# A change to a kernel

A Trainium2 kernel in raw Bass. Each change is traced through the code before it is run; then its result is given, and at the end why.

## The inputs

From the reference program:

~~~python
kernel_name = 'mk_conv_seq_d1_conv_nhwc512_0f6552'
_drawn_inputs = setup_inputs
def setup_inputs(seed: int = 0):
    np.random.seed(seed)
    _w = jnp.asarray
    def _rec_inputs():
        import jax
        import jax.numpy as jnp
        _gk = jax.random.key(seed)
        x = -0.0001748 + 1 * jax.random.normal(jax.random.fold_in(_gk, 1), (16, 30, 30, 512), jnp.float32)
        return x
    x = _rec_inputs()
    def _L0_conv_setup():
        import jax, jax.numpy as jnp
        import numpy as np
        D_MODEL = 512
        NUM_HEADS = 8
        BIAS_SIZE = 2 * 30 - 1
        LN_EPS = 1e-05
        def _spatial_bias_matrix(spatial_bias, H, W):
            idx = jnp.arange(H * W)
            hh, ww = (idx // W, idx % W)
            dist = jnp.abs(hh[:, None] - hh[None, :]) + jnp.abs(ww[:, None] - ww[None, :])
            return spatial_bias[:, 0][dist]
        key = jax.random.key(seed)
        ks = jax.random.split(key, 12)
        d = D_MODEL
        s = 1.0 / np.sqrt(d)
        inp = {'x': jax.random.normal(ks[0], (16, 30, 30, d), dtype=jnp.float32), 'wq': jax.random.normal(ks[1], (d, d), dtype=jnp.float32) * s, 'bq': jnp.zeros((d,), jnp.float32), 'wk': jax.random.normal(ks[2], (d, d), dtype=jnp.float32) * s, 'bk': jnp.zeros((d,), jnp.float32), 'wv': jax.random.normal(ks[3], (d, d), dtype=jnp.float32) * s, 'bv': jnp.zeros((d,), jnp.float32), 'wo': jax.random.normal(ks[4], (d, d), dtype=jnp.float32) * s, 'bo': jnp.zeros((d,), jnp.float32), 'ln_gamma': jnp.ones((d,), jnp.float32), 'ln_beta': jnp.zeros((d,), jnp.float32), 'spatial_bias': jax.random.normal(ks[5], (BIAS_SIZE, BIAS_SIZE), dtype=jnp.float32) * 0.02}
        return inp
    _L0_conv_all = _L0_conv_setup()
    _L0_conv_in = {k: v for k, v in _L0_conv_all.items() if k in ('wq', 'bq', 'wk', 'bk', 'wv', 'bv', 'wo', 'bo', 'ln_gamma', 'ln_beta', 'spatial_bias', )}
    del _L0_conv_all
    return {
        "x": x,
        "L0_conv_wq": _L0_conv_in["wq"],
        "L0_conv_bq": _L0_conv_in["bq"],
        "L0_conv_wk": _L0_conv_in["wk"],
        "L0_conv_bk": _L0_conv_in["bk"],
        "L0_conv_wv": _L0_conv_in["wv"],
        "L0_conv_bv": _L0_conv_in["bv"],
        "L0_conv_wo": _L0_conv_in["wo"],
        "L0_conv_bo": _L0_conv_in["bo"],
        "L0_conv_ln_gamma": _L0_conv_in["ln_gamma"],
        "L0_conv_ln_beta": _L0_conv_in["ln_beta"],
        "L0_conv_spatial_bias": _L0_conv_in["spatial_bias"],
    }
def setup_inputs(seed=0):
    import zlib
    import numpy as np
    out = dict(_drawn_inputs(seed))
    spreads = {'L0_conv_bq': (0.0, 0.8),
     'L0_conv_bk': (0.0, 2.0),
     'L0_conv_bv': (0.0, 0.1),
     'L0_conv_bo': (0.0, 0.1),
     'L0_conv_ln_gamma': (1.0, 0.2),
     'L0_conv_ln_beta': (0.0, 0.1)}
    factors = {'L0_conv_spatial_bias': 39.002}
    for name, (base, spread) in spreads.items():
        noise = np.random.default_rng([zlib.crc32(name.encode()), seed]).standard_normal(out[name].shape)
        drawn = base * np.exp(spread * noise) if base else spread * noise
        out[name] = jnp.asarray(drawn.astype(out[name].dtype))
    for name, factor in factors.items():
        out[name] = (out[name] * factor).astype(out[name].dtype)
    return out
~~~

## The kernel

This version passes the check below. Parts that the changes do not touch are left out, as marked.

~~~python
from contextlib import ExitStack
import concourse.bass as bass
from concourse import mybir
F32 = mybir.dt.float32
F32R = mybir.dt.float32r
ALU = mybir.AluOpType
ACT = mybir.ActivationFunctionType
B, GRID, D, HEADS = 16, 30, 512, 8
S = GRID * GRID
DK = D // HEADS
TT = 120
NT = -(-S // TT)
LAST = S - (NT - 1) * TT
HALF = S // 2
QUAD = 32
BLOCKS = -(-HALF // QUAD)
SK = BLOCKS * QUAD
KT = D // 128
PAIRS = HEADS // 2
PER_PAIR = GRID // 2
UNITS = PAIRS * PER_PAIR
PER_GROUP = 5
PAIR_GROUPS = -(-PER_PAIR // PER_GROUP)
GROUPS = PAIRS * PAIR_GROUPS
BIAS = 2 * GRID - 1
WIN = HALF // GRID + 2 * (PER_PAIR - 1)
# ... lines 27 to 30 left out
TERMS = [(0, 0), (0, 1), (1, 0)]
KEY, QUERY = 0, 1
PIECES = [(KEY, 0), (KEY, 1), (QUERY, 0), (QUERY, 1)]
AHEAD = 6
RING = 7
STATS = 4
# ... lines 37 to 62 stand in the diff
X_BLOCKS = XB // QUAD
X_TILES = -(-S // XB)
BANK = {item: n % 2 for n, item in enumerate(SEQUENCE)}
PROLOGUE = [("first_xt", t) for t in range(NT)] + pieces(4) + [value(t) for t in range(NT)] + pieces(5, (0, 1, 2)) + [("bv_wo", 0)]
PROLOGUE_STEPS = {-6: [value(0), value(1), value(2)], -4: [value(3), value(4), value(5)],
                  -2: [value(6), value(7)] + pieces(5, (0, 1, 2)) + [("bv_wo", 0)]}
def bank_of(item):
    if item[0] in ("first_xt", "final"):
        return item[1] % 2
    if item[0] == "bv_wo":
        return 0
    return BANK[item]
def wanted(item, first, last):
    if item[0] == "out":
        return not first
    if item[0] == "value" or item[0] == "piece" and item[1] >= PAIRS:
        return not last
    return True
def background(u, first, last):
    work = [item for item in GAPS.get(u, []) if wanted(item, first, last)]
    if last:
        work += [("final", t) for t in range(NT) if FINAL_UNITS[t] == u]
    return work
def order(first, last):
    return [w for u in range(END) for w in background(u, first, last)]
def evicted(u, first, last):
    items = [item for item in SEQUENCE if EVICT.get(item) == u and wanted(item, first, last)]
    if last:
        items += [("final", t) for t in range(NT) if FINAL_EVICT[t] == u]
    return items
def out_tiles(u, first, last):
    return [w for w in evicted(u, first, last) if w[0] in ("out", "final")]
def in_bank(items, bank):
    return [w for w in items if bank_of(w) == bank]
BANKS = 2
COUNTS = [[len(in_bank(PROLOGUE, bank)), len(in_bank(order(True, False), bank)),
           len(in_bank(order(False, False), bank))] for bank in range(BANKS)]
class Image:
    def __init__(self, b, first=False, last=False):
        self.b, self.first, self.last = b, first, last
        self.units = END if last else UNITS
        self.order = order(first, last)
    def start(self, bank):
        before, in_first, in_middle = COUNTS[bank]
        return before + (0 if self.first else (self.b - 1) * in_middle + in_first)
    def use(self, item):
        bank = bank_of(item)
        return self.start(bank) + in_bank(self.order, bank).index(item)
    def unit(self, u):
        return self.b * UNITS + u
    def pair(self, p):
        return self.b * PAIRS + p
    def group(self, g):
        return self.b * GROUPS + g
    def live(self, u):
# ... lines 118 to 124 stand in the diff
        return evicted(u, self.first, self.last) if u >= 0 else []
    def out_tiles(self, u):
        return [w for w in out_tiles(u, self.first, self.last) if w[0] == "out"] if u >= 0 else []
    def finals(self, u):
        return [w for w in out_tiles(u, self.first, self.last) if w[0] == "final"] if u >= 0 else []
class Prologue:
    b, first, last = -1, True, False
    def use(self, item):
        return in_bank(PROLOGUE, bank_of(item)).index(item)
    def pair(self, p):
        return p - PAIRS
def images(eng, body):
    im = Image(0, first=True)
    for u in range(-AHEAD, UNITS):
        body(im, u)
    for b in range(1, B - 1):
        im = Image(b)
        for u in range(UNITS):
            body(im, u)
    im = Image(B - 1, last=True)
# ... lines 145 to 148 left out
def rows(t):
    return LAST if t == NT - 1 else TT
def group_of_tile(t):
    return min(2 * t + 1, PER_PAIR - 1) // PER_GROUP
def tiles_to(gi):
    return min(NT, -(-(gi + 1) * PER_GROUP * 2 * GRID // TT))
def x_rows(t):
    return min(XB, S - XB * t)
def x_tiles_to(token):
    return -(-token // XB)
def value_rows(t):
    half, j = divmod(t, NT // 2)
    return half, TT * j, min(TT, HALF - TT * j)
def group_units(g):
    return min(PER_GROUP, PER_PAIR - g % PAIR_GROUPS * PER_GROUP)
def attention_layernorm(nc, x, wq, bq, wk, bk, wv, bv, wo, bo, gamma, beta, spatial_bias, out):
    x_t = x.rearrange("b h w d -> b (h w) d")
    out_t = out.rearrange("b h w d -> b (h w) d")
    with ExitStack() as ctx:
        def sb(name, shape, dt=F32):
            return ctx.enter_context(nc.sbuf_tensor(name, shape, dt))
        def sem(name):
            return ctx.enter_context(nc.semaphore(name))
        def dram(name, shape, dt):
            return nc.dram_tensor(name, shape, dt, kind="Internal").ap()
        w_split = dram("w_split", [PAIRS, 128, 2, 2, KT, 128], F32)
        v_dram = dram("v_dram", [2, 2, SK, D], F32)
        bias_grid = dram("bias_grid", [BIAS + 2, BIAS], F32)
        w_sb = sb("w_sb", [128, 2, 2, KT, 128], F32R)
        wv_sb = sb("wv_sb", [128, 2, KT, D], F32R)
        wo_sb = sb("wo_sb", [128, 2, KT, D], F32R)
        window = sb("window", [128, WIN, GRID])
        with nc.sbuf_tensor("last_tokens", [TT, NT, D], F32) as last_tokens:
            pass
        xt = sb("xt", [128, 2, KT, S], F32R)
        values = sb("values", [128, 2, BLOCKS, 128])
        stage = sb("stage", [TT, 2, D])
        q_sb = sb("q_sb", [128, 2, S + 2])
        k_sb = sb("k_sb", [128, 2, S])
# ... lines 188 to 193 stand in the diff
        bo_all = sb("bo_all", [TT, D])
        gamma_all = sb("gamma_all", [TT, D])
        beta_all = sb("beta_all", [TT, D])
        bq_col = sb("bq_col", [128, PAIRS])
        bk_col = sb("bk_col", [128, PAIRS])
        bv_col = sb("bv_col", [128, PAIRS])
# ... lines 200 to 206 left out
        stats = sb("stats", [TT, SLOTS, 6])
        mean_var = sb("mean_var", [TT, SLOTS, 2])
        var_eps = sb("var_eps", [TT, SLOTS])
        rstd = sb("rstd", [TT, SLOTS])
        constants = sb("constants", [TT, 2])
        minus_one = sb("minus_one", [128, 4])
        minus_half, eps_col = constants[:, 0:1], constants[:, 1:2]
        prob_flat = prob[:, :, :, :].rearrange("p r h k -> p (r h k)")
# ... lines 215 to 221 stand in the diff
            return flat_ap[:, at:at + KT * D].rearrange("p (k n) -> p k n", k=KT)
        raw_wk, raw_wq = weight_view(turned_flat, 0), weight_view(turned_flat, KT * D)
        raw_wv, raw_wo = weight_view(prob_flat, 0), weight_view(value_flat, 0)
        chunk = prob_flat[:, KT * D:KT * D + WIN * BIAS]
        wk_split = wo_sb[:, :, :, 0:D - 128]
        wq_split = ctx_flat[:, KT * TT:KT * TT + 2 * KT * (D - 128)].bitcast(F32R).rearrange(
            "p (a k n) -> p a k n", a=2, k=KT)
        bv_wide = ctx_flat[:, 0:KT * TT].rearrange("p (k t) -> p k t", k=KT)
# ... lines 230 to 241 left out
        wq_kept = sem("wq_kept")
# ... lines 243 to 272 left out
        bank_full = [sem(f"bank_full{i}") for i in range(BANKS)]
        bank_free = [sem(f"bank_free{i}") for i in range(BANKS)]
        first_hi = sem("first_hi")
        x_turn = sem("x_turn")
        x_hi = sem("x_hi")
        x_lo = sem("x_lo")
        first_x_in = [sem(f"first_x_in{t}") for t in range(NT)]
# ... lines 280 to 286 stand in the diff
        res_in = [sem(f"res_in{i}") for i in range(SLOTS)]
        last_in = [sem(f"last_in{t}") for t in range(NT)]
        res_bias = sem("res_bias")
        final_bias = sem("final_bias")
        final_hi = sem("final_hi")
        final_lo = sem("final_lo")
# ... lines 293 to 298 left out
        stored = [sem(f"stored{i}") for i in range(SLOTS)]
        block = ctx.enter_context(nc.Block())
        pro = Prologue()
        def first_x(t):
            if t < SLOTS:
                return x_nat[:, t, :]
            at = 2 * KT * D + (t - SLOTS) * D
            return turned_flat[0:TT, at:at + D]
        def y_of(t, final):
# ... lines 308 to 314 stand in the diff
            return slice(half * HALF, (half + 1) * HALF)
        @block.sync
        def _(sp):
            def by_rows(w):
                return w.rearrange("(t p) n -> p t n", p=128)
            sp.dma_start(line_raw, spatial_bias[:, 0:1].rearrange("a b -> b a"),
                         allow_slow_non_contiguous=True).then_inc(line_in, 16)
            sp.dma_start(raw_wk[:, :, 0:128], by_rows(wk)[:, :, 0:128]).then_inc(wk0_raw, 16)
            for t in range(NT):
                sp.dma_start(first_x(t)[0:rows(t), :], x_t[0, t * TT:t * TT + rows(t), :]).then_inc(first_x_in[t], 16)
            for dst, src in ((bk_col, bk), (bq_col, bq), (bv_col, bv)):
                sp.dma_start(dst[:, :], src.rearrange("(t p) -> p t", p=128), allow_slow_non_contiguous=True
                             ).then_inc(columns_in, 16)
            sp.wait_ge(grid_made, 5)
            sp.dma_start(bias_grid, grid).then_inc(grid_kept, 16)
            sp.wait_ge(chunk_cleared, 1)
            sp.wait_ge(grid_kept, 16)
            for a in range(2):
                for r in range(2):
                    row, r0 = 2 * QUAD * a + QUAD * r, 3 + HALF // GRID * r - a
                    lines = bass.AP(tensor=bias_grid.tensor, offset=bias_grid.offset + r0 * BIAS,
                                    ap=[[1, GRID], [1, (WIN - 1) * BIAS + GRID]])
                    sp.dma_start(chunk[row:row + GRID, 0:(WIN - 1) * BIAS + GRID], lines).then_inc(chunk_in, 16)
            sp.wait_ge(pad_cleared, 1)
            for b in range(2):
                for r in range(2):
                    sp.dma_start(v_dram[b, r, HALF:SK, :], stage[0:SK - HALF, 0, :]).then_inc(v_padded, 16)
            def keep_split(kind, first, rest, src, kept):
                sp.wait_ge(lo_done[first], 1)
                for part in range(2):
                    sp.dma_start(w_split[0, :, kind, part, :, :], w_sb[:, kind, part, :, :].bitcast(F32)).then_inc(kept, 16)
                sp.wait_ge(lo_done[rest], 1)
                for p in range(1, PAIRS):
                    for part in range(2):
                        sp.dma_start(w_split[p, :, kind, part, :, :],
                                     src[:, part, :, 128 * p - 128:128 * p].bitcast(F32)).then_inc(kept, 16)
            keep_split(KEY, "wk0", "wk", wk_split, wk_kept)
            sp.dma_start(raw_wo, by_rows(wo)).then_inc(wo_raw, 16)
            def keep_value(im, t):
                half, j, n = value_rows(t)
                sp.wait_ge(v_staged, NT * (im.b + 1) + t + 1)
# ... lines 356 to 362 stand in the diff
                for a in range(4):
# ... lines 364 to 377 stand in the diff
            def store(im, work):
                t, final = work[1], work[0] == "final"
                b = B - 1 if final else im.b - 1
                sp.wait_ge(shifted, out_no(im, work) + 1)
                sp.dma_start(out_t[b, t * TT:t * TT + rows(t), :], y_of(t, final)).then_inc(stored[t % SLOTS], 16)
            def body(im, u):
                for work in im.evicted(u):
                    if work[0] == "value":
# ... lines 386 to 388 left out
                if u < 0:
                    for work in PROLOGUE_STEPS.get(u - 1, []):
                        if work[0] == "value":
                            keep_value(pro, work[1])
                    if u == -5:
                        for dst, src in ((bo_all, bo), (gamma_all, gamma), (beta_all, beta)):
                            sp.dma_start(dst[:, :], src.rearrange("(a d) -> a d", a=1).broadcast_to([TT, D])
                                         ).then_inc(small_in, 16)
                        keep_split(QUERY, "wq0", "wq", wq_split, wq_kept)
# ... lines 398 to 420 stand in the diff
                elif u == X_UNITS[0] + 2:
                    for use in pieces(PAIRS - 1):
                        sp.wait_ge(bank_full[bank_of(use)], im.use(use) + 1)
                    for t in range(NT):
                        sp.dma_start(y_of(t, True), x_t[B - 1, t * TT:t * TT + rows(t), :]).then_inc(last_in[t], 16)
            images(sp, body)
            for i in range(SLOTS):
                sp.wait_ge(stored[i], 16 * (NT // SLOTS) * B)
        @block.tensor
        def _(pe):
            def bank_wait(im, use):
                bank, n = bank_of(use), im.use(use)
                if not known(n):
                    pe.wait_ge(bank_free[bank], n)
            def first_xt(t):
                use = ("first_xt", t)
                bank, tile, n = bank_of(use), first_x(t), rows(t)
                bank_wait(pro, use)
                pe.wait_ge(first_x_in[t], 16)
                for k in range(KT):
                    last = pe.transpose(r_ps[:, bank, k * TT:k * TT + n], tile[0:n, 128 * k:128 * k + 128], ident[0:n, 0:n])
                last.then_inc(bank_full[bank], 1)
            def first_xt_ready(t):
                use = ("first_xt", t)
                pe.wait_ge(bank_free[bank_of(use)], pro.use(use) + 1)
            def piece(im, p, j):
                kind, half = PIECES[j]
                use = ("piece", p, j)
                bank, pair = bank_of(use), im.pair(p)
                bank_wait(im, use)
# ... lines 451 to 458 stand in the diff
                    else:
                        pe.wait_ge(w_in[kind], 16 * pair)
                for k in range(KT):
                    for i, (a, c) in enumerate(TERMS):
                        last = pe.matmul(r_ps[:, bank, 0:HALF], w_sb[:, kind, a, k, :], xt[:, c, k, columns(half)],
                                         start=(k == 0 and i == 0), stop=(k == KT - 1 and i == PARTS - 1))
                last.then_inc(bank_full[bank], 1)
            def value_tile(im, t):
                bank = bank_of(("value", t))
                half, j, n = value_rows(t)
                at = HALF * half + j
                bank_wait(im, ("value", t))
                if im is not pro:
                    pe.wait_ge(x_lo, X_TILES * im.b + x_tiles_to(at + n))
                elif t == 0:
                    pe.wait_ge(lo_done["wv"], 1)
                for k in range(KT):
                    for i, (a, c) in enumerate(TERMS):
                        last = pe.matmul(r_ps[0:n, bank, :], xt[:, a, k, at:at + n], wv_sb[:, c, k, :],
                                         start=(k == 0 and i == 0), stop=(k == KT - 1 and i == PARTS - 1))
                last.then_inc(bank_full[bank], 1)
            def bv_through_wo(im):
                use = ("bv_wo", 0)
                bank = bank_of(use)
                bank_wait(im, use)
                pe.wait_ge(bv_widened, KT)
                pe.wait_ge(wo_raw, 16)
                for k in range(KT):
                    last = pe.matmul(r_ps[0:TT, bank, :], bv_wide[:, k, :], raw_wo[:, k, :], start=(k == 0), stop=(k == KT - 1))
                last.then_inc(bank_full[bank], 1)
            def out_tile(im, work):
                t = work[1]
                bank = bank_of(work)
# ... lines 492 to 494 left out
                else:
                    pe.wait_ge(split_lo, out_no(im, work) + 1)
                for k in range(KT):
                    for i, (a, c) in enumerate(TERMS):
                        last = pe.matmul(r_ps[0:TT, bank, :], ctx_split[:, t % 2, a, k, :], wo_sb[:, c, k, :],
                                         start=(k == 0 and i == 0), stop=(k == PAIRS - 1 and i == PARTS - 1))
                last.then_inc(bank_full[bank], 1)
            def work_on(im, work):
                if work[0] == "first_xt":
                    first_xt(work[1])
                elif work[0] == "piece":
                    piece(im, work[1], work[2])
                elif work[0] == "value":
                    value_tile(im, work[1])
                elif work[0] == "bv_wo":
# ... lines 510 to 512 left out
            def scores(im, u):
                p, v = divmod(u, PER_PAIR)
                unit = im.unit(u)
                if v == 0:
                    of = pro if im.first and u == 0 else im
                    for bank in range(BANKS):
                        mine = pieces(PAIRS if of is pro else p, (3,) if p == 1 else range(4))
                        mine = [of.use(use) + 1 for use in mine if bank_of(use) == bank]
                        if mine:
                            pe.wait_ge(bank_free[bank], mine[-1])
                        elif p == 1:
                            pe.wait_ge(bank_free[bank], im.start(bank))
                if not known(unit, 1):
                    pe.wait_ge(scores_min, 2 * (unit - 1))
                for a in range(2):
                    q0 = GRID * (2 * v + a)
                    for r in range(2):
                        row = 2 * QUAD * a + QUAD * r
                        for head in range(2):
                            d = slice(DK * head, DK * head + DK)
                            last = pe.matmul(s_ps[row:row + QUAD, u % 2, head, 0:HALF], q_sb[d, p % 2, q0:q0 + QUAD],
                                             k_sb[d, p % 2, columns(r)], start=True, stop=True, skip_group_check=True)
                last.then_inc(scores_full, 1)
            def context(im, g):
                p, gi = divmod(g, PAIR_GROUPS)
                n, group = group_units(g), im.group(g)
                pe.wait_ge(turned, im.unit(PER_PAIR * p + PER_GROUP * gi + n))
                if gi == 0:
                    pe.wait_ge(v_in[p % 2], 64 * (PAIRS // 2 * im.b + p // 2 + 1))
                if not known(group):
                    pe.wait_ge(ctx_kept, group)
                for j in range(BLOCKS):
                    for a in range(2):
                        half = slice(2 * QUAD * a, 2 * QUAD * a + 2 * QUAD)
                        for head in range(2):
                            d = slice(DK * head, DK * head + DK)
                            last = pe.matmul(pv_ps[d, a, 0:n * GRID].rearrange("d (u w) -> d u w", u=n),
                                             values[half, p % 2, j, d],
                                             prob_t[half, g % 2, 0:n, head, QUAD * j:QUAD * j + GRID],
# ... lines 552 to 554 left out
            for t in range(NT):
                work_on(pro, ("first_xt", t))
            for work in pieces(4):
                work_on(pro, work)
            pe.wait_ge(q_cleared, 1)
            def body(im, u):
# ... lines 561 to 564 left out
                if u < 0:
                    for work in PROLOGUE_STEPS.get(u, []):
                        work_on(pro, work)
# ... lines 568 to 572 left out
            images(pe, body)
        @block.scalar
        def _(act):
# ... lines 576 to 579 left out
            def next_weights(kind, p):
                act.dma_start(w_sb[:, kind, :, :, :].bitcast(F32), w_split[(p + 1) % PAIRS, :, kind]
                              ).then_inc(w_in[kind], 16)
            def first_hi_of(t):
                m, bank = rows(t), bank_of(("first_xt", t))
                act.wait_ge(bank_full[bank], pro.use(("first_xt", t)) + 1)
                nc.scalar.activation(xt[:, 0, :, t * TT:t * TT + m],
                                     r_ps[:, bank, 0:KT * TT].rearrange("p (k t) -> p k t", k=KT)[:, :, 0:m],
                                     ACT.Copy).then_inc(first_hi, 1)
            def keep_piece(im, p, j):
                kind, half = PIECES[j]
                use = ("piece", p, j)
                bank, pair = bank_of(use), im.pair(p)
                if not known(pair, 1):
                    act.wait_ge(scores_full, PER_PAIR * (pair - 1))
                act.wait_ge(bank_full[bank], im.use(use) + 1)
                dst, bias = (q_sb, bq_col) if kind == QUERY else (k_sb, bk_col)
                nc.scalar.activation(dst[:, p % 2, columns(half)], r_ps[:, bank, 0:HALF], ACT.Identity,
                                     bias=bias[:, p % PAIRS:p % PAIRS + 1]).then_inc(bank_free[bank], 1)
                if half and not (im is pro and p == PAIRS) and not (im.last and p == PAIRS - 1):
                    next_weights(kind, p)
            def stage_value(im, t):
                use = ("value", t)
                bank = bank_of(use)
                half, j, n = value_rows(t)
                if im is pro and t == 0:
                    act.wait_ge(lo_done["wq"], 1)
# ... lines 607 to 627 stand in the diff
                              ).then_inc(v_in[p % 2], 16)
            def exponentials(im, u):
                s = im.unit(u) // 2 % STATS
                for head in range(2):
                    c = u % 2 * 2 + head
                    act.wait_ge(scores_min, 2 * im.unit(u) + head + 1)
                    nc.scalar.activation(prob[:, im.unit(u) % RING, head, 0:HALF], prob[:, im.unit(u) % RING, head, 0:HALF], ACT.Exp,
# ... lines 635 to 640 left out
            def normalise(im, u):
                s = im.unit(u) // 2 % STATS
                act.wait_ge(weight_done, im.unit(u) // 2 + 1)
                for head in range(2):
                    c = u % 2 * 2 + head
                    nc.scalar.activation(prob[:, im.unit(u) % RING, head, 0:HALF], prob[:, im.unit(u) % RING, head, 0:HALF], ACT.Copy,
                                         scale=weight[:, s, c:c + 1]).then_inc(prob_done, 1)
            def keep_context(im, g):
                p, gi = divmod(g, PAIR_GROUPS)
                n, q0 = group_units(g), gi * PER_GROUP * 2 * GRID
                act.wait_ge(pv_full, im.group(g) + 1)
# ... lines 652 to 658 stand in the diff
            def final_split(im, t):
                m = rows(t)
                act.wait_ge(ctx_kept, GROUPS * im.b + GROUPS - PAIR_GROUPS + group_of_tile(t) + 1)
                use = ("final", t - 2) if t >= 2 else ("out", NT - 2 + t)
                act.wait_ge(bank_full[bank_of(use)], im.use(use) + 1)
                nc.scalar.activation(ctx_split[:, t % 2, 0, :, 0:m], ctx_sb[:, :, t * TT:t * TT + m], ACT.Copy
# ... lines 665 to 676 left out
            act.dma_start(raw_wk[:, :, 128:D], by_rows(wk)[:, :, 128:D]).then_inc(wk_raw, 16)
            for t in range(5, NT):
                first_hi_of(t)
            act.dma_start(raw_wq[:, :, 128:D], by_rows(wq)[:, :, 128:D]).then_inc(wq_raw, 16)
# ... lines 681 to 683 left out
            keep_piece(pro, 4, 0)
            act.wait_ge(wk_raw, 16)
            weight_hi("wk", wk_split[:, 0], raw_wk[:, :, 128:D])
            keep_piece(pro, 4, 1)
            act.wait_ge(wq_raw, 16)
            weight_hi("wq", wq_split[:, 0], raw_wq[:, :, 128:D], q_scale)
            act.wait_ge(bq_scaled, 1)
            keep_piece(pro, 4, 2)
            keep_piece(pro, 4, 3)
            def body(im, u):
                for work in im.evicted(u):
                    if work[0] == "piece":
                        keep_piece(im, *work[1:])
                    elif work[0] == "value":
# ... lines 698 to 706 left out
                if u < 0:
# ... lines 708 to 712 left out
                    if u == -5:
                        act.wait_ge(wk_kept, 16 * 2 * PAIRS)
                        next_weights(KEY, 0)
                    if u == -2:
                        act.wait_ge(wq_kept, 16 * 2 * PAIRS)
# ... lines 718 to 722 left out
                if im.first and u == 0:
                    use = ("bv_wo", 0)
                    act.wait_ge(bank_full[bank_of(use)], pro.use(use) + 1)
                    act.wait_ge(lo_done["wo"], 1)
                    for i in range(4):
                        load_values(im, 0, i)
                if u in LOADS and not (im.last and LOADS[u][0] == PAIRS):
                    load_values(im, *LOADS[u])
                for t in range(NT):
                    if im.last and FINAL_UNITS[t] - 1 == u:
                        final_split(im, t)
            images(act, body)
        @block.vector
        def _(dve):
            pitch = grid.ap[0][0]
            centre = (GRID + 1) * BIAS + GRID - 1
            def quadrant(n):
                sh, sw = ((1, 1), (1, -1), (-1, 1), (-1, -1))[n]
                to = bass.AP(tensor=grid.tensor, offset=grid.offset + centre, ap=[[pitch, 1], [sh * BIAS, GRID], [sw, GRID]])
                by_distance = bass.AP(tensor=line_raw.tensor, offset=line_raw.offset, ap=[[pitch, 1], [1, GRID], [1, GRID]])
# ... lines 743 to 748 left out
            def first_lo_of(t):
                use = ("first_xt", t)
                m, bank = rows(t), bank_of(use)
                dve.wait_ge(first_hi, t + 1)
                nc.vector.tensor_tensor(xt[:, 1, :, t * TT:t * TT + m],
                                        r_ps[:, bank, 0:KT * TT].rearrange("p (k t) -> p k t", k=KT)[:, :, 0:m],
                                        xt[:, 0, :, t * TT:t * TT + m].bitcast(F32), ALU.subtract
                                        ).then_inc(bank_free[bank], 1)
# ... lines 757 to 766 stand in the diff
            def biased_scores(im, u):
                unit, v = im.unit(u), u % PER_PAIR
                s, w0 = im.unit(u) // 2 % STATS, WIN - HALF // GRID - 2 * v
                dve.wait_ge(scores_full, unit + 1)
                if not known(unit, RING - 1):
                    dve.wait_ge(turned, unit + 1 - RING)
                for head in range(2):
                    c = u % 2 * 2 + head
                    nc.vector.tensor_tensor_reduce(
                        prob[:, im.unit(u) % RING, head, 0:HALF], s_ps[:, u % 2, head, 0:HALF],
                        window[:, w0:w0 + HALF // GRID, :].rearrange("p a c -> p (a c)"),
                        1.0, BIG, ALU.add, ALU.min, own[:, s, 0, c:c + 1]).then_inc(scores_min, 1)
            def turn(im, u):
                p, v = divmod(u, PER_PAIR)
                g = PAIR_GROUPS * p + v // PER_GROUP
# ... lines 782 to 789 stand in the diff
                                    in_=prob[:, im.unit(u) % RING, :, :].rearrange("p h k -> p (h k)")).then_inc(turned, 1)
            def out_sum(im, work):
                t, final = work[1], work[0] == "final"
                y = y_of(t, final)
                i, m, n = t % SLOTS, rows(t), out_no(im, work) + 1
                bank, use = bank_of(work), im.use(work)
                dve.wait_ge(bank_full[bank], use + 1)
# ... lines 797 to 800 left out
                nc.vector.tensor_tensor(y, r_ps[0:m, bank, :], y, ALU.add).then_inc(bank_free[bank], 1)
                dve.wait_ge(bank_free[bank], use + 1)
# ... lines 803 to 808 left out
            def out_norm(im, work):
                t, n = work[1], out_no(im, work) + 1
                i, m, y = t % SLOTS, rows(t), y_of(t, work[0] == "final")
# ... lines 812 to 815 left out
            def final_split(im, t):
                m, src = rows(t), ctx_sb[:, :, t * TT:t * TT + rows(t)]
# ... lines 818 to 824 left out
            for t in range(NT):
# ... lines 826 to 841 left out
            nc.vector.memset(prob[:, :, :, HALF:SK], 0.0).then_inc(prob_cleared, 1)
            dve.wait_ge(prob_cleared, 1)
            def body(im, u):
# ... lines 845 to 851 left out
                if u < 0:
                    if u == -3:
                        weight_lo("wo", wo_sb[:, 1, :, :], wo_sb[:, 0, :, :], raw_wo)
                    if u == -1:
# ... lines 856 to 858 left out
                        dve.wait_ge(bank_full[bank], pro.use(use) + 1)
                        nc.vector.tensor_tensor(bo_all[:, :], r_ps[0:TT, bank, :], bo_all[:, :], ALU.add
                                                ).then_inc(bank_free[bank], 1)
                        dve.wait_ge(bank_free[bank], pro.use(use) + 1)
# ... lines 863 to 874 left out
        def _(pool):
# ... lines 876 to 883 left out
            nc.gpsimd.memset(q_sb[:, :, S:S + 2], 0.0).then_inc(q_cleared, 1)
            nc.gpsimd.memset(stage[:, :, :], 0.0).then_inc(pad_cleared, 1)
            pool.wait_ge(chunk_in, 64)
            mirrored = bass.AP(tensor=chunk.tensor, offset=chunk.offset + GRID - 1,
# ... lines 888 to 905 left out
            def split_context(im, work):
                t, m, n = work[1], rows(work[1]), out_no(im, work)
                pool.wait_ge(ctx_kept, GROUPS * (im.b - 1) + GROUPS - PAIR_GROUPS + group_of_tile(t) + 1)
                if t >= 2:
                    use = (work[0], t - 2)
                    pool.wait_ge(bank_full[bank_of(use)], im.use(use) + 1)
                src = ctx_sb[:, :, t * TT:t * TT + m]
                nc.gpsimd.tensor_copy(ctx_split[:, t % 2, 0, :, 0:m], src).then_inc(split_hi, 1)
                pool.wait_ge(split_hi, n + 1)
                nc.gpsimd.tensor_tensor(ctx_split[:, t % 2, 1, :, 0:m], src, ctx_split[:, t % 2, 0, :, 0:m].bitcast(F32),
                                        ALU.subtract).then_inc(split_lo, 1)
# ... lines 917 to 923 stand in the diff
                nc.gpsimd.tensor_copy(xt[:, 0, :, XB * t:XB * t + m], turned_x).then_inc(x_hi, 1)
            def x_split_lo(im, t):
                n, m = X_TILES * im.b + t, x_rows(t)
                turned_x = x_turned[:, t % 2, 0:KT * QUAD * -(-m // QUAD)].rearrange("p (k t) -> p k t", k=KT)[:, :, 0:m]
                pool.wait_ge(x_hi, n + 1)
                nc.gpsimd.tensor_tensor(xt[:, 1, :, XB * t:XB * t + m], turned_x,
                                        xt[:, 0, :, XB * t:XB * t + m].bitcast(F32), ALU.subtract).then_inc(x_lo, 1)
            def add_bias(im, work):
# ... lines 932 to 936 left out
                else:
                    pool.wait_ge(res_in[t % SLOTS], 16 * (NT // SLOTS * (im.b - 1) + t // SLOTS + 1))
                    nc.gpsimd.tensor_tensor(y, y, bo_all[0:rows(t), :], ALU.add).then_inc(res_bias, 1)
            def reciprocal_std(im, work):
                t, n = work[1], out_no(im, work) + 1
                i, m = t % SLOTS, rows(t)
# ... lines 943 to 948 left out
            def body(im, u):
# ... lines 950 to 953 left out
                if u < 0:
                    if u == -1:
                        use = ("bv_wo", 0)
                        pool.wait_ge(bank_free[bank_of(use)], pro.use(use) + 1)
                    return
                for work in im.out_tiles(u - 1) + im.finals(u):
                    reciprocal_std(im, work)
                for t in range(X_TILES):
# ... lines 962 to 968 stand in the diff
                        split_context(im, ("out", t))
                    if u == X_UNITS[-1] + t and im.last:
                        add_bias(im, ("final", t))
            images(pool, body)
class Before:
    def __init__(self, im):
        self.b, self.first = im.b - 1, im.b == 1
    def unit(self, u):
        return self.b * UNITS + u
    def pair(self, p):
        return self.b * PAIRS + p
# ... lines 980 to 983 left out
def kernel(**inputs):
# ... lines 985 to 994 left out
    out = nc.dram_tensor("out", (B, GRID, GRID, D), _mybir.dt.float32, kind="ExternalOutput").ap()
# ... lines 996 to 998 left out
~~~

## The check

Each version is built for the chip and then run in the instruction-level simulator with its race detector on. The run must end, and the outputs must be finite and agree with the reference within bounds. A version can fail by a data race, a semaphore race, a deadlock, NaN or inf, wrong values, a read of memory that it has not written, or a refusal by the build. The simulator fills memory that was never written with NaN and refuses most reads of bytes that still belong to an earlier tile.

## Change 1, to the kernel above

~~~diff
--- before.py
+++ after.py
@@ -37,26 +37,27 @@
 SLOTS = 4
 END = UNITS + 10
 PV_UNITS = [6, 10, 16, 20, 26, 30, 36, 40, 46, 50, 56, 60]
-SPLIT_UNITS = [0, 0, 3, 5, 6, 10, 13, 15]
-LOAD_X = [20, 22, 26, 29]
-X_UNITS = [30, 31, 32, 33, 34, 36, 38, 40]
+SPLIT_UNITS = [0, 0, 3, 5, 9, 13, 15, 16]
+LOAD_X = [24, 26, 29, 31, 33, 35, 37, 39]
+X_UNITS = [30, 31, 32, 36, 37, 40, 41, 43]
+STAGE_SLOT = [0, 1, 2, 3, 0, 1, 0, 1]
+STAGES = 4
 LOADS = {5: (1, 0), 7: (1, 1), 9: (1, 2), 11: (1, 3), 21: (2, 0), 23: (2, 1), 25: (2, 2), 27: (2, 3),
-         35: (3, 0), 37: (3, 1), 39: (3, 2), 41: (3, 3), 55: (4, 0), 57: (4, 1), 58: (4, 2), 59: (4, 3)}
+         35: (3, 0), 37: (3, 1), 39: (3, 2), 41: (3, 3), 56: (4, 0), 57: (4, 1), 58: (4, 2), 59: (4, 3)}
 FINAL_UNITS = [54, 54, 58, 58, 60, 62, 62, 64]
 FINAL_EVICT = [57, 57, 61, 61, 62, 64, 65, 66]
-def pv_groups(u, last=False):
-    return [g for g, at in enumerate(PV_UNITS) if (min(at, UNITS) if last else at) == u]
+def pv_groups(u):
+    return [g for g, at in enumerate(PV_UNITS) if at == u]
 def pieces(p, js=range(4)):
     return [("piece", p, j) for j in js]
 def value(t):
     return ("value", t)
 def out(t):
     return ("out", t)
-GAPS = {2: pieces(1, (3,)) + [out(0)], 4: [out(1), out(2)], 8: [out(3)] + pieces(2, (0,)), 12: [out(4)] + pieces(2, (1,)),
-        14: [out(5)] + pieces(2, (2,)), 18: [out(6)] + pieces(2, (3,)), 22: [out(7)] + pieces(3, (0,)),
-        24: pieces(3, (1, 2)), 28: pieces(3, (3,)), 32: [value(0), value(1)], 34: [value(2), value(3)],
-        38: [value(4), value(5)], 42: [value(6)] + pieces(4, (0,)), 44: pieces(4, (1, 2)), 48: pieces(4, (3,)),
-        52: [value(7)] + pieces(5, (0,)), 54: pieces(5, (1,)), 58: pieces(5, (2,))}
+GAPS = {2: [out(0)] + pieces(1, (3,)), 4: [out(1)], 8: [out(2)] + pieces(2, (0,)), 12: [out(3)] + pieces(2, (2,)),
+        14: [out(4), out(5)], 18: pieces(2, (3, 1)), 22: [out(6), out(7)], 24: pieces(3, (0, 2)), 28: pieces(3, (3, 1)),
+        32: [value(0), value(1)], 34: [value(2)], 38: [value(3), value(4)], 42: [value(5), value(6)], 44: pieces(4, (2,)),
+        48: pieces(4, (0, 1)), 52: pieces(4, (3,)) + [value(7)], 54: pieces(5, (0, 1)), 58: pieces(5, (2,))}
 SEQUENCE = [item for u in sorted(GAPS) for item in GAPS[u]]
 EVICT = {item: u + (2 if n and item[0] != "out" else 1) for u in GAPS for n, item in enumerate(GAPS[u])}
 XB = 128
@@ -118,7 +119,7 @@
         return not (self.first and u < 0) and not (self.last and u >= UNITS)
     def groups(self, u):
         before = [] if self.first else [(Before(self), g) for g in pv_groups(u + UNITS)]
-        return before + [(self, g) for g in pv_groups(u, self.last) if u < UNITS or self.last]
+        return before + [(self, g) for g in pv_groups(u) if u < UNITS or self.last]
     def background(self, u):
         return background(u, self.first, self.last)
     def evicted(self, u):
@@ -188,6 +189,8 @@
         prob = sb("prob", [128, RING, 2, SK])
         prob_t = sb("prob_t", [128, 2, PER_GROUP, 2, SK])
         ctx_sb = sb("ctx_sb", [128, PAIRS, S])
+        with nc.sbuf_tensor("x_turned", [128, 2, D], F32) as x_turned:
+            pass
         ctx_split = sb("ctx_split", [128, 2, 2, PAIRS, TT], F32R)
         tokens = sb("tokens", [128, SLOTS, D])
         x_nat = y = tokens
@@ -215,7 +218,7 @@
         turned_flat = prob_t[:, :, :, :, :].rearrange("p s u h k -> p (s u h k)")
         value_flat = values[:, :, :, :].rearrange("p s j d -> p (s j d)")
         ctx_flat = ctx_sb[:, :, :].rearrange("p a s -> p (a s)")
-        x_turned = ctx_flat[:, (PAIRS - 1) * S - 300:(PAIRS - 1) * S - 300 + 2 * D].rearrange("p (i d) -> p i d", i=2)
+        stage_too = ctx_flat[0:TT, (PAIRS - 1) * S - 300:(PAIRS - 1) * S - 300 + 2 * D].rearrange("p (i d) -> p i d", i=2)
         grid = value_flat[0:1, 0:(BIAS + 2) * BIAS]
         line_raw = value_flat[0:1, (BIAS + 2) * BIAS:(BIAS + 3) * BIAS]
         def weight_view(flat_ap, at):
@@ -280,7 +283,7 @@
         x_in = [sem(f"x_in{i}") for i in range(SLOTS)]
         w_in = [sem(f"w_in{i}") for i in range(2)]
         v_staged = sem("v_staged")
-        v_kept = [sem(f"v_kept{i}") for i in range(2)]
+        v_kept = [sem(f"v_kept{i}") for i in range(STAGES)]
         v_in = [sem(f"v_in{i}") for i in range(2)]
         split_hi = sem("split_hi")
         split_lo = sem("split_lo")
@@ -308,7 +311,10 @@
             return last_tokens[0:rows(t), t, :] if final else y[0:rows(t), t % SLOTS, :]
         def staged(im, t):
             n = value_rows(t)[2]
-            return turned_flat[0:n, t * D:t * D + D] if im is pro else stage[0:n, t % 2, :]
+            return turned_flat[0:n, t * D:t * D + D] if im is pro else (
+                stage[0:n, STAGE_SLOT[t], :] if STAGE_SLOT[t] < 2 else stage_too[0:n, STAGE_SLOT[t] - 2, :])
+        def kept_in(i, images):
+            return 16 * STAGE_SLOT.count(i) * images
         def out_no(im, work):
             return NT * (im.b if work[0] == "final" else im.b - 1) + work[1]
         def columns(half):
@@ -356,7 +362,7 @@
                 if im.b > 0:
                     for i in range(2):
                         sp.wait_ge(v_in[i], 64 * PAIRS // 2 * im.b)
-                sp.dma_start(v_dram[(im.b + 1) % 2, half, j:j + n, :], staged(im, t)).then_inc(v_kept[t % 2], 16)
+                sp.dma_start(v_dram[(im.b + 1) % 2, half, j:j + n, :], staged(im, t)).then_inc(v_kept[STAGE_SLOT[t]], 16)
             def exchange(im, x):
                 s = im.unit(x) // 2 % STATS
                 sp.wait_ge(exp_done, 2 * im.unit(x + 2))
@@ -364,14 +370,13 @@
                     c = a ^ 1
                     sp.dma_start(other[QUAD * a:QUAD * a + QUAD, s, :, :], own[QUAD * c:QUAD * c + QUAD, s, :, :]
                                  ).then_inc(exchanged[s], 16)
-            def load_x(b, t):
+            def load_x(b, t, a):
                 n = x_rows(t)
                 blocks, m = -(-n // QUAD), min(QUAD, n)
-                for a in range(128 // QUAD):
-                    part = bass.AP(tensor=x.tensor, offset=x.offset + (b * S + XB * t) * D + QUAD * a,
-                                   ap=[[D, m], [128, KT], [QUAD * D, blocks], [1, QUAD]])
-                    sp.dma_start(x_nat[QUAD * a:QUAD * a + m, t % SLOTS, 0:KT * blocks * QUAD].rearrange(
-                        "p (k b c) -> p k b c", k=KT, b=blocks), part).then_inc(x_in[t % SLOTS], 16)
+                part = bass.AP(tensor=x.tensor, offset=x.offset + (b * S + XB * t) * D + QUAD * a,
+                               ap=[[D, m], [128, KT], [QUAD * D, blocks], [1, QUAD]])
+                sp.dma_start(x_nat[QUAD * a:QUAD * a + m, t % SLOTS, 0:KT * blocks * QUAD].rearrange(
+                    "p (k b c) -> p k b c", k=KT, b=blocks), part).then_inc(x_in[t % SLOTS], 16)
             def load_residual(b, t):
                 sp.dma_start(y[0:rows(t), t % SLOTS, :], x_t[b, t * TT:t * TT + rows(t), :]
                              ).then_inc(res_in[t % SLOTS], 16)
@@ -398,23 +403,24 @@
                     return
                 for work in im.out_tiles(u - 4) + im.finals(u - 2):
                     store(im, work)
-                for work in im.out_tiles(u - 5):
+                for work in im.out_tiles(u - 6):
                     if work[0] == "out" and work[1] + SLOTS < NT:
                         t = work[1]
                         sp.wait_ge(stored[t % SLOTS], 16 * (NT // SLOTS * (im.b - 1) + t // SLOTS + 1))
                         load_residual(im.b - 1, t + SLOTS)
                 if not im.last:
+                    for t in range(X_TILES):
+                        if u == LOAD_X[t] and t >= SLOTS:
+                            sp.wait_ge(x_turn, X_TILES * im.b + t - SLOTS + 1)
+                        elif u == LOAD_X[t] and im.first:
+                            use = ("first_xt", t)
+                            sp.wait_ge(bank_full[bank_of(use)], pro.use(use) + 1)
+                        elif u == LOAD_X[t]:
+                            sp.wait_ge(stored[t], 16 * NT // SLOTS * im.b)
+                        for a in range(128 // QUAD):
+                            if u == LOAD_X[t] + a // 2:
+                                load_x(im.b + 1, t, a)
                     for t in range(SLOTS):
-                        if u == LOAD_X[t]:
-                            if im.first:
-                                use = ("first_xt", t)
-                                sp.wait_ge(bank_full[bank_of(use)], pro.use(use) + 1)
-                            else:
-                                sp.wait_ge(stored[t], 16 * NT // SLOTS * im.b)
-                            load_x(im.b + 1, t)
-                        if u == X_UNITS[t]:
-                            sp.wait_ge(x_turn, X_TILES * im.b + t + 1)
-                            load_x(im.b + 1, t + SLOTS)
                         if u == X_UNITS[t + SLOTS]:
                             sp.wait_ge(x_turn, X_TILES * im.b + t + SLOTS + 1)
                             load_residual(im.b, t)
@@ -451,8 +457,8 @@
                 if im is pro and j == 0:
                     first_xt_ready(NT - 2)
                     first_xt_ready(NT - 1)
-                if j == 0 and p == PAIRS and im is not pro:
-                    pe.wait_ge(x_lo, X_TILES * (im.b + 1))
+                if p == PAIRS and im is not pro:
+                    pe.wait_ge(x_lo, X_TILES * im.b + x_tiles_to(HALF * (half + 1)))
                 if half == 0:
                     if known(pair):
                         pe.wait_ge(lo_done[("wk0", "wq0")[kind]], 1)
@@ -607,21 +613,26 @@
                 elif im is not pro:
                     if im.b == 0 and t == 0:
                         act.wait_ge(v_padded, 64)
-                    act.wait_ge(v_kept[t % 2], 16 * (NT // 2 * (im.b + 1) + t // 2))
+                    i = STAGE_SLOT[t]
+                    if i >= 2 and im.first:
+                        act.wait_ge(wq_kept, 16 * 2 * PAIRS)
+                    elif i >= 2:
+                        act.wait_ge(split_lo, NT * im.b)
+                    act.wait_ge(v_kept[i], kept_in(i, im.b + 1) + 16 * STAGE_SLOT[:t].count(i))
                 act.wait_ge(bank_full[bank], im.use(use) + 1)
                 nc.scalar.activation(staged(im, t), r_ps[0:n, bank, :], ACT.Copy).then_inc(bank_free[bank], 1)
                 act.wait_ge(bank_free[bank], im.use(use) + 1)
                 act.nop(nofuse=True).then_inc(v_staged, 1)
-            def load_values(im, p, i):
+            def load_values(im, p, n):
                 b, p = (im.b, p) if p < PAIRS else (im.b + 1, 0)
                 pair = PAIRS * b + p
-                if i == 0:
+                if n == 0:
                     if p == 0:
-                        for bank in range(2):
-                            act.wait_ge(v_kept[bank], 16 * NT // 2 * (b + 1))
+                        for i in range(STAGES):
+                            act.wait_ge(v_kept[i], kept_in(i, b + 1))
                     if pair > 1:
                         act.wait_ge(pv_full, PAIR_GROUPS * (pair - 1))
-                a, r = divmod(i, 2)
+                a, r = divmod(n, 2)
                 row = 2 * QUAD * a + QUAD * r
                 act.dma_start(values[row:row + QUAD, p % 2, :, :],
                               v_dram[b % 2, r, :, 128 * p:128 * p + 128].rearrange("(j k) d -> k j d", k=QUAD)
@@ -652,7 +663,8 @@
                 if p == 0 and not im.first:
                     act.wait_ge(split_lo, NT * (im.b - 1) + tiles_to(gi))
                 if g == GROUPS - PAIR_GROUPS - 1 and not im.last:
-                    act.wait_ge(x_lo, X_TILES * (im.b + 1))
+                    for i in range(2, STAGES):
+                        act.wait_ge(v_kept[i], kept_in(i, im.b + 2))
                 nc.scalar.activation(
                     ctx_sb[:, p, q0:q0 + n * 2 * GRID].rearrange("d (u a w) -> d u a w", u=n, a=2),
                     pv_ps[:, :, 0:n * GRID].rearrange("d a (u w) -> d u a w", u=n), ACT.Copy).then_inc(ctx_kept, 1)
@@ -757,10 +769,9 @@
             def turn_x(im, t):
                 n, width = X_TILES * im.b + t, KT * QUAD * -(-x_rows(t) // QUAD)
                 dve.wait_ge(x_in[t % SLOTS], 64 * (X_TILES // SLOTS * im.b + t // SLOTS + 1))
-                if t == 0 and im.first:
-                    dve.wait_ge(wq_kept, 16 * 2 * PAIRS)
-                elif t == 0:
-                    dve.wait_ge(split_lo, NT * im.b)
+                if t == 0 and not im.first:
+                    use = ("out", NT - 1)
+                    dve.wait_ge(bank_full[bank_of(use)], im.use(use) + 1)
                 if n >= 2:
                     dve.wait_ge(x_lo, n - 1)
                 nc.vector.transpose(out=x_turned[:, t % 2, 0:width], in_=x_nat[:, t % SLOTS, 0:width]).then_inc(x_turn, 1)
@@ -782,8 +793,8 @@
                 group = im.group(g)
                 dve.wait_ge(prob_done, 2 * im.unit(u) + 2)
                 if im.first and u == 0:
-                    for i in range(2):
-                        dve.wait_ge(v_kept[i], 16 * NT // 2)
+                    for i in range(STAGES):
+                        dve.wait_ge(v_kept[i], kept_in(i, 1))
                 if v % PER_GROUP == 0 and not known(group, 1):
                     dve.wait_ge(pv_full, group - 1)
                 nc.vector.transpose(out=prob_t[:, g % 2, v % PER_GROUP, :, :].rearrange("p h k -> p (h k)"),
@@ -917,7 +928,7 @@
             def x_split_hi(im, t):
                 n, m = X_TILES * im.b + t, x_rows(t)
                 if t == 0:
-                    for use in pieces(PAIRS - 1, (2, 3)):
+                    for use in pieces(PAIRS - 1):
                         pool.wait_ge(bank_full[bank_of(use)], im.use(use) + 1)
                 pool.wait_ge(x_turn, n + 1)
                 turned_x = x_turned[:, t % 2, 0:KT * QUAD * -(-m // QUAD)].rearrange("p (k t) -> p k t", k=KT)[:, :, 0:m]
@@ -962,7 +973,7 @@
                     if X_UNITS[t] == u and not im.last:
                         x_split_hi(im, t)
                         x_split_lo(im, t)
-                for work in im.out_tiles(u + 2):
+                for work in (im.out_tiles(1) if u == 0 else []) + im.out_tiles(u + 2):
                     add_bias(im, work)
                 for t in range(NT):
                     if SPLIT_UNITS[t] == u and not im.first:
~~~

### Trace

1. Hunks in order.
 - Constants: `SPLIT_UNITS`, `LOAD_X` (now eight), `X_UNITS`, `STAGE_SLOT`, `STAGES`, one `LOADS` key (55 to 56), `GAPS` reordered, hence `BANK` and `EVICT`.
 - `pv_groups` loses `last`.
 - `x_turned` becomes a released SBUF tensor ahead of `ctx_split`; `stage_too` takes its old place in `ctx_sb`.
 - `v_kept` becomes four semaphores; `staged`, `kept_in`, `keep_value` follow.
 - `load_x` is split by `a`; the SP body reschedules x and residual loads.
 - `piece` waits `x_lo` per half.
 - `stage_value`, `load_values`, `keep_context`, `turn_x`, `turn`, `x_split_hi` and the pool body change waits.

2. `pv_groups`: the largest entry of `PV_UNITS` is 60 = `UNITS`, so `min(at, UNITS)` changed nothing. No effect.

3. What does `x_turned` share? It is freed at once, so `ctx_split` starts at the same place, the idiom of `last_tokens` and `xt`. `ctx_split` is 2·2·4·120·4 = 7680 B per partition, `x_turned` 2·512·4 = 4096 B: all of slot 0 and 256 B of slot 1.
 - Write after read: `turn_x` at t = 0 waits `bank_full` of `("out", 7)` with `+ 1`. PE issues out 6 before out 7, and matmuls complete in program order (the Trainium skill's TensorE page), so both slots have been read. Image 0 splits no outs.
 - Other direction: image b+1's `split_context` writes after image b's `x_split_lo` reads. Pool waits `ctx_kept` of group 9. PE issues that context at unit 50, after piece (4,1) at 48 waited `x_lo` for x_tiles_to(900) = 8. Ordered.
 - Image 15 loads no x, so `final_split` cannot meet it.

4. `stage_too` is ctx columns 2400 to 3424: pair 2 from 600, pair 3 to 724. Values 2 and 3 use it, evicted at 35 and 39.
 - Image 0: `wq_split` occupies 480 to 3552; ACT waits `wq_kept` 128.
 - Image b: the last reader of the old context is `split_context`; `split_lo >= 8b` is exactly its eight increments per image.
 - Later overwrite: group 8 (q0 = 600, pair 2) is the first group touching it. It waits `v_kept[2]` and `[3]` at 16(b+2): 16 from the prologue plus b+1 images. The DMA has left. The old `x_lo` wait protected only the old `x_turned`, so its removal is sound.

5. `v_kept` counts: slots 0 and 1 hold three tiles, slots 2 and 3 one.
 - Prologue total 48, 48, 16, 16, which `turn` and the first `load_values` ask for.
 - Image 0, t = 4: 48 + 16 = 64, exactly everything issued on slot 0 by then; t = 6: 80. Every wait asks for the full total issued, so concurrent prologue DMAs cannot satisfy it partially.
 - Loads for pair 4 ask for `kept_in(i, im.b + 2)` at unit 56; value 7 is evicted at 54. Reachable.

6. Banks. Numbering `SEQUENCE` 0 to 31: out0 0, (1,3) 1, out1 2, out2 3, (2,0) 4, out3 5, (2,2) 6, out4 7, out5 8, (2,3) 9, (2,1) 10, out6 11, out7 12, (3,0) 13, (3,2) 14, (3,3) 15, (3,1) 16, values 0–6 17–23, (4,2) 24, (4,0) 25, (4,1) 26, (4,3) 27, value 7 28, pair 5 29–31. Parity gives the bank; PE gates each use on the former one, so increments per bank stay serial.

7. `scores` waits `mine[-1]`, the last j in list order, not the last use. Does the new order break it?
 - Pair 2, bank 0: j 0, 1, 2 are numbers 4, 10, 6; the wait covers 6, not (2,1). In images with outs, PE's `bank_wait` for out 7 at unit 22 covers 10 before the scores of unit 30 (PE body 24, given `AHEAD` 6).
 - Pair 3, bank 0: (3,1) is 16, the wait covers 14. Value 1 at PE 32 covers it.
 - Pair 4, bank 0: (4,1) is 26, the wait covers 24. Value 7 at PE 52 covers it before body 54.
 - Image 0 has no out 7, and the last image no values; these need another path.

8. Image 0, pair 2: scores 30 wait `scores_min` 58, so unit 28 is biased; that needs `turned` 22, so turn 21, so `prob_done` 44, so `normalise` 21 on ACT. (2,1) is evicted at the top of ACT body 20. If `normalise` 21 comes at body 20 or later, ACT order closes it; the calling lines are left out. Only a `normalise` two or more units ahead could leave a gap, and even then a DVE turn ahead of unit 28's biasing would narrow it. Last image, pair 3: scores 45 need turn 36, (3,1) was evicted at 30: wide margin. The remaining doubt is image 0 only.

9. Weights: next loads are triggered at eviction of half 1; in each order half 0 of a kind precedes its half 1 on PE (0,2,3,1 and 2,0,1,3), so `w_sb` is not overwritten early. q/k overwrites wait `scores_full`: pair 5 at 55 needs unit 59, issued at PE 52.

10. x loads. Tiles 0–3 at 24, 26, 29, 31 wait `stored`; out 6 and 7 are evicted at 23 and stored at 27, before 29 and 31. Tiles 4–7 at 33, 35, 37, 39 wait `x_turn` 1–4, from units 29, 30, 31, 35. Four DMAs give 64 per tile as `turn_x` asks. Parts a = 2, 3 come a unit later, behind the same queue's wait. Residuals at 37, 40, 41, 43 wait `x_turn` 5–8, whose loads were issued by 34, 36, 38, 40. No SP cycle.
 Value needs: value 2 ends at 360, three tiles by 32, PE 34; value 3 four tiles by 36, PE 38; value 6 seven by 41, PE 42. Piece (4,2) reads columns 0:450, four tiles, matching its wait.
 `x_split_hi` overwrites `xt` only after all four pieces of pair 3.

11. Out path: splits 2–7 at 3, 5, 9, 13, 15, 16 wait outs 0–5, on PE at 2, 4, 8, 12, 14, 14. Outs 4 and 5 at 14 need splits at 9 and 13. Residuals 4–7 load at 9, 11, 15, 19; their bias adds come at 13, 13, 21, 21. `ctx_kept` group 2 needs split 7, pool 16, against context at 16. No cycle. `out_tiles(1)` is empty, so the added pool term does nothing.

12. Prologue: pieces 4 use banks 1, 0, 0, 1; (4,2) waits for (4,1), which ACT keeps earlier. For j ascending `mine[-1]` is the largest there. No stall.

13. Forecast: a pass. The riskiest access is image 0's read of `k_sb` half 1 of pair 2, not covered by `mine[-1]` but apparently closed by `dve.wait_ge(turned, unit + 1 - RING)` through ACT's order. Should that chain be shorter than it seems, a data race is what would appear.

Verdict before the run: it passes the check (chance of passing: 79 in 100).

### Result

The version failed with a data race.

~~~text
RaceCondition: Single-core race (core 0)
READ(k_sb) without proper synchronization with prior op WRITE(k_sb) which is Activation instruction #162, but this READ is only synchronized with Activation instructions through #161.
Prior Instruction I-32298 : ACT Activation wait:S[bank_full0]>=15 out=[dt.float32@k_sb_set+450:[[1800, 128], [1, 450]]] in=[dt.float32@r_ps_set:[[1024, 128], [1, 450]], dt.float32@bk_col_set+2:[[4, 128], [1, 1]], 1, 0] func=ActivationFunctionType.Identity  update:S[bank_free0]++1
Current Instruction I-4948 :  PE Matmult out=[dt.float32@s_ps_set+65536:[[2048, 32], [1, 450]]] in=[dt.float32@k_sb_set+450:[[1800, 64], [1, 450]], dt.float32@q_sb_set:[[1804, 64], [1, 32]]] start_tensor_calc=True stop_tensor_calc=True tile_size=(64, 32) tile_position=(0, 32) 
~~~

## Trying a fix

Step 7 names this gap for image 0: the write with `bank_full0>=15` and bias column 2 evicts piece (2,1), use 14, while scores of unit 30 wait `mine[-1]`, only 14. Step 8's indirect chain does not close it. The wait must cover the bank's largest use, for every pair.

~~~diff
--- before.py
+++ after.py
@@ -526,5 +526,5 @@
                         mine = [of.use(use) + 1 for use in mine if bank_of(use) == bank]
                         if mine:
-                            pe.wait_ge(bank_free[bank], mine[-1])
+                            pe.wait_ge(bank_free[bank], max(mine))
                         elif p == 1:
                             pe.wait_ge(bank_free[bank], im.start(bank))
~~~

`max(mine)` makes the scores of unit 30 wait for `bank_free0` 15, the increment of the write in the message, and covers (3,1) and (4,1) likewise. ACT evicts (2,1) at unit 20, (3,1) at 30 and (4,1) at 50, while PE issues the corresponding scores at 24, 38 and 54, so no cycle is expected. The remaining risk is a second fault in the new x or stage reuse that this race hid; the counts recomputed there hold. Chance of passing: 87 in 100.

The patched version passed the check.

The pass confirms that `max(mine)` removes the race and that no fault lay hidden behind it in the simulator; the patched version was not run on a chip. It is a cure: PE now waits for the write it reads. The reordered `GAPS` stays whole, and scores can no longer start ahead of (2,1), (3,1) or (4,1), which they read. The cover of pairs 3 and 4 was not tested alone. The forecast's PE units rest partly on left-out calling lines.

## Why change 1 failed

The deciding rule comes from the code and the message: a read of what another engine wrote needs a wait that covers its own writer. `scores` builds `mine` in order of `j`, so its last element is the largest only if each bank takes its highest `j` last. Before the change pair 2 ran in ascending `j`, and that protected these lines.

The Trainium skill's overview calls unsynchronised access by independent engines a real hazard, so a chip could read the old half when ACT is late; whether it would is not run.

The trace in hindsight. Step 7 found the right place: "the wait covers 6, not (2,1)". Step 8 went wrong by closing it with an indirect chain that depended on `normalise` 21 following the eviction at 20. No printed line says so, and the message shows that the chain stops before the write. Step 8 also set aside the possible lookahead by saying that a DVE turn would narrow the gap; that closes nothing unless the turn waits for an ACT instruction issued after the write, which no printed line shows.

The printed code sufficed for suspicion: the direct wait is one short, and no printed line puts a larger `bank_free` wait of PE for bank 0 before the read. The `bank_wait` of (3,2) has the count 15, but the message shows that no such wait came before this read.

Step 7's out 7 cover holds only for images with outs. For pair 3 in the last image, step 8's "wide margin" likewise rests on ACT's issue order, which is not printed, and not on a direct wait; the patched version gives a direct one. Step 13 named the right access but forecast a pass.

To carry over. When work sharing a counting semaphore is reordered, check that every wait taking the last list element still takes the largest count, in each bank and also in the first and last image where other items drop out. An indirect chain through another engine orders a read after a write only if that engine issues the instruction that the chain waits for after the write, so it can be relied on only where that order is known.
